# Hand-off of the expert unit tables from the vector engine to the tensor engine in a cross-attention plus routed FFN kernel

A Trainium2 kernel in raw Bass, reviewed for correctness before it was run.

## The reference

~~~python
import numpy as np
import jax
import jax.numpy as jnp
def _softmax(x, axis=-1):
    return jax.nn.softmax(x, axis=axis)
def _gelu(x):
    return jax.nn.gelu(x, approximate=True)
def _silu(x):
    return jax.nn.silu(x)
def _sigmoid(x):
    return jax.nn.sigmoid(x)
def _layernorm(x, axis=-1, eps=1e-05):
    m = jnp.mean(x, axis=axis, keepdims=True)
    v = jnp.var(x, axis=axis, keepdims=True)
    return (x - m) / jnp.sqrt(v + eps)
def _scatter_add(tgt, idx, src, axis=0):
    return tgt.at[idx].add(src)
def _segment_sum(src, seg, n):
    return jax.ops.segment_sum(src, seg, n)
kernel_name = 'mk_xattn_ffn_d1_seqx_r2_80f759'
def setup_inputs(seed: int=0):
    np.random.seed(seed)
    _w = jnp.asarray
    def _rec_inputs():
        import jax
        import jax.numpy as jnp
        _rk = jax.random.key(seed)
        x = -0.000125 + 0.9999 * jax.random.normal(jax.random.fold_in(_rk, 1), (8, 100, 512), jnp.float32)
        _lenS = 100 - jax.random.randint(jax.random.fold_in(_rk, 7), (8,), 0, max(1, 100 // 4) + 1, jnp.int32)
        _lenS2 = 722 - jax.random.randint(jax.random.fold_in(_rk, 8), (8,), 0, max(1, 722 // 4) + 1, jnp.int32)
        _ctx_1024P = jax.random.normal(jax.random.fold_in(_rk, 11), (8, 16, 512), jnp.float32)
        _ctx_1024c = jax.random.dirichlet(jax.random.fold_in(_rk, 511), 0.3 * jnp.ones((16,), jnp.float32), (8, 722))
        _ctx_1024t = jnp.einsum('bsk,bkd->bsd', _ctx_1024c, _ctx_1024P)
        _ctx_1024t = _ctx_1024t * jax.lax.rsqrt(jnp.mean(jnp.square(_ctx_1024t)) + 1e-12) * 0.953939
        ctx_1024 = -1.78809e-06 + 0.0312453 * (_ctx_1024t + 0.3 * jax.random.normal(jax.random.fold_in(_rk, 611), (8, 722, 512), jnp.float32))
        return (x, ctx_1024)
    x, ctx_1024 = _rec_inputs()
    def _L0_xattn_setup():
        import jax, jax.numpy as jnp
        import numpy as np
        E, T, H, F = (16, 1024, 512, 2048)
        key = jax.random.key(seed)
        kx, k1, k2, k3 = jax.random.split(key, 4)
        s = 1.0 / np.sqrt(H)
        return {'x': jax.random.normal(kx, (E, T, H), dtype=jnp.float32), 'w1': jax.random.normal(k1, (E, F, H), dtype=jnp.float32) * s, 'v1': jax.random.normal(k2, (E, F, H), dtype=jnp.float32) * s, 'w2': jax.random.normal(k3, (E, F, H), dtype=jnp.float32) * s}
    _L0_xattn_all = _L0_xattn_setup()
    _L0_xattn_in = {k: v for k, v in _L0_xattn_all.items() if k in ()}
    del _L0_xattn_all
    def _L0_ffn_setup():
        import jax, jax.numpy as jnp
        import numpy as np
        B, S, D, F, E = (2, 1024, 512, 1024, 16)
        key = jax.random.key(seed)
        k = jax.random.split(key, 4)
        scale1 = float(np.sqrt(2.0 / D))
        scale2 = float(np.sqrt(2.0 / F))
        return {'h': jax.random.normal(k[0], (B, S, D), dtype=jnp.float32), 'router_w': jax.random.normal(k[1], (D, E), dtype=jnp.float32) * (1.0 / np.sqrt(D)), 'w1': jax.random.normal(k[2], (E, D, F), dtype=jnp.float32) * scale1, 'b1': jnp.zeros((E, F), dtype=jnp.float32), 'w2': jax.random.normal(k[3], (E, F, D), dtype=jnp.float32) * scale2, 'b2': jnp.zeros((E, D), dtype=jnp.float32)}
    _L0_ffn_all = _L0_ffn_setup()
    _L0_ffn_in = {k: v for k, v in _L0_ffn_all.items() if k in ('router_w', 'w1', 'b1', 'w2', 'b2')}
    del _L0_ffn_all
    return {'x': x, 'ctx_1024': ctx_1024, 'L0_ffn_router_w': _L0_ffn_in['router_w'], 'L0_ffn_w1': _L0_ffn_in['w1'], 'L0_ffn_b1': _L0_ffn_in['b1'], 'L0_ffn_w2': _L0_ffn_in['w2'], 'L0_ffn_b2': _L0_ffn_in['b2']}
def reference(x, ctx_1024, L0_ffn_router_w, L0_ffn_w1, L0_ffn_b1, L0_ffn_w2, L0_ffn_b2):
    import jax
    import jax.numpy as jnp
    def _L0_xattn_ref(x, w1, v1, w2):
        import jax, jax.numpy as jnp
        import numpy as np
        E, T, H, F = (16, 1024, 512, 2048)
        x1 = jnp.einsum('eth,efh->etf', x, w1)
        x2 = jnp.einsum('eth,efh->etf', x, v1)
        h = jax.nn.gelu(x1, approximate=True) * x2
        return jnp.einsum('etf,efh->eth', h, w2)
    def _L0_ffn_ref(h, router_w, w1, b1, w2, b2):
        import jax, jax.numpy as jnp
        import numpy as np
        B, S, D, F, E = (2, 1024, 512, 1024, 16)
        b, s, d = h.shape
        x = h.reshape(-1, d)
        logits = x @ router_w
        assign = jnp.argmax(logits, axis=-1)
        w = jax.nn.sigmoid(jnp.take_along_axis(logits, assign[:, None], axis=1)[:, 0])
        hh = jnp.einsum('nd,edf->nef', x, w1) + b1
        hh = jax.nn.gelu(hh, approximate=False)
        all_out = jnp.einsum('nef,efd->ned', hh, w2) + b2
        out = jnp.take_along_axis(all_out, assign[:, None, None], axis=1)[:, 0, :]
        out = out * w[:, None]
        return out.reshape(b, s, d)
    x = x + _L0_xattn_ref(_layernorm(x, axis=-1), ctx_1024, ctx_1024, ctx_1024)
    x = x + _L0_ffn_ref(_layernorm(x, axis=-1), L0_ffn_router_w, L0_ffn_w1, L0_ffn_b1, L0_ffn_w2, L0_ffn_b2)
    return x
_drawn_inputs = setup_inputs
def setup_inputs(seed=0):
    import zlib
    import numpy as np
    out = dict(_drawn_inputs(seed))
    spreads = {'L0_ffn_b1': (0.0, 0.416), 'L0_ffn_b2': (0.0, 0.407)}
    factors = {}
    for name, (base, spread) in spreads.items():
        noise = np.random.default_rng([zlib.crc32(name.encode()), seed]).standard_normal(out[name].shape)
        drawn = base * np.exp(spread * noise) if base else spread * noise
        out[name] = jnp.asarray(drawn.astype(out[name].dtype))
    for name, factor in factors.items():
        out[name] = (out[name] * factor).astype(out[name].dtype)
    return out
~~~

## The kernel before

This version failed with a data race:

~~~text
RaceCondition: Single-core race (core 0)
READ(starts) without proper synchronization with prior op WRITE(starts) which is DVE instruction #193, but this READ is only synchronized with DVE instructions through #192.
Prior Instruction I-2093 : DVE TensorTensor out=[dt.int32@starts_set:[[16, 1], [1, 16]]] in=[dt.float32@end_f_set:[[16, 1], [1, 16]], dt.int32@n_i_set:[[16, 1], [1, 16]]] op=AluOpType.subtract 
Current Instruction I-745 :  PE TensorLoad out=[R[PE_tmp_load_starts_738]] in=[dt.int32@starts_set:R[PE_tmp_743][[16, 1], [1, 1]], dt.int32@starts_set:R[PE_tpb_base_hi][[16, 1], [1, 1]]] 
~~~

~~~python
from contextlib import ExitStack
import numpy as np
import concourse.bass as bass
from concourse import mybir
F32 = mybir.dt.float32
I32 = mybir.dt.int32
U32 = mybir.dt.uint32
ALU = mybir.AluOpType
ACT = mybir.ActivationFunctionType
AX = mybir.AxisListType
P = 128
NB, T, D, S = 8, 100, 512, 722
E, F = 16, 1024
TOK = NB * T
KD = D // P
KF = F // P
SC = -(-S // P)
CW = [min(P, S - P * c) for c in range(SC)]
HC = SC // 2
SA = HC * P
REST = CW[-1] // 16 * 16
U = 32
Q = P // U
DQ = D // Q
FQ = F // Q
CAP = TOK
PER = CAP // U
NCOL = E * PER
MAXU = E - 1 + -(-(TOK - E + 1) // U)
XW = DQ + 1
ROW = D + Q * XW
SLOTS = 4
XG = 4
EPS = 1e-5
EARLY = ((1, 0), (1, 0), (1, 0), (1, 0), (1, 0), (1, 0), (3, 1), (3, 3))
C_ID, C_NH = 0, P
C_ONE = P + 1
C_TRI = C_ONE + T
C_EM = C_TRI + T
C_Q = C_EM + E
C_UPTO = C_Q + 1
C_J = C_UPTO + E * E
C_ALL = C_J + MAXU + 2
def shape_constants():
    c = np.zeros((P, C_ALL), np.float32)
    p = np.arange(P)
    c[:, C_ID:C_ID + P] = np.eye(P)
    c[:, C_NH] = -0.5
    c[:, C_ONE:C_ONE + T] = 1
    c[:, C_TRI:C_TRI + T] = p[:, None] < np.arange(T)
    c[:, C_EM:C_EM + E] = CAP * (np.arange(E) - E)
    c[:, C_Q] = p // U
    c[:, C_UPTO:C_UPTO + E * E] = (np.arange(E)[:, None] >= np.arange(E)).ravel()
    c[:, C_J:C_J + MAXU + 2] = np.arange(MAXU + 2)
    return c
def build(nc, x, ctx_main, ctx_rest, ctxT_a, ctxT_b, router, w1, b1, w2, b2, consts, tok, no_tok, out):
    rows = nc.dram_tensor("rows", (E * CAP, ROW), F32).ap()
    tok_at = nc.dram_tensor("tok_at", (U, NCOL), U32).ap()
    tok_cells = tok_at.rearrange("t (c o) -> (t c) o", o=1)
    out_q = out.rearrange("b t (q d) -> (b t q) d", q=Q)
    with ExitStack() as stack:
        def sb(name, shape, dt=F32):
            return stack.enter_context(nc.sbuf_tensor(name, shape, dt))
        def sem(name):
            return stack.enter_context(nc.semaphore(name))
        def sems(name, n):
            return [sem(f"{name}{i}") for i in range(n)]
        W1 = sb("W1", [P, SLOTS, KD, F])
        W2 = sb("W2", [P, SLOTS, KF, D])
        con = sb("con", [P, C_ALL])
        rw = sb("rw", [P, KD, E])
        b1s = sb("b1s", [P, E, KF])
        toks = sb("toks", [T, NB], U32)
        ctx0, ctx1 = sb("ctx0", [P, SC * D]), sb("ctx1", [P, SC * D])
        ctxT0, ctxT1 = sb("ctxT0", [P, KD * S]), sb("ctxT1", [P, KD * S])
        cxs = [c[:, :].rearrange("p (c d) -> p c d", c=SC) for c in (ctx0, ctx1)]
        ctxTs = [[c[:, KD * lo:KD * hi].rearrange("p (k s) -> p k s", k=KD) for lo, hi in ((0, SA), (SA, S))]
                 for c in (ctxT0, ctxT1)]
        xin = sb("xin", [T, 3, D])
        xn = sb("xn", [T, D])
        xnT = sb("xnT", [P, KD, T])
        hidT = sb("hidT", [P, SC, T])
        tT = sb("tT", [P, KD, T])
        row = sb("row", [T, 2, ROW])
        bn_x, ag_x, ve_x, rs_x = sb("bn_x", [T, 6]), sb("ag_x", [T, 2]), sb("ve_x", [T, 1]), sb("rs_x", [T, 1])
        bn_t, ag_t, ve_t, rs_t = sb("bn_t", [T, 6]), sb("ag_t", [T, 2]), sb("ve_t", [T, 1]), sb("rs_t", [T, 1])
        top, cand, who, gate = sb("top", [T, 1]), sb("cand", [T, E]), sb("who", [T, 1]), sb("gate", [T, 1])
        hot, hot_sum = sb("hot", [T, E]), sb("hot_sum", [T, E])
        rank_tmp, rank = sb("rank_tmp", [T, E]), sb("rank", [T, 1])
        pos = [sb(f"pos{i}", [T, 1], U32) for i in range(2)]
        cell = [sb(f"cell{i}", [T, 1], U32) for i in range(2)]
        pos_hi, pos_lo = sb("pos_hi", [T, 1], U32), sb("pos_lo", [T, 1], U32)
        n_i, ends, starts = sb("n_i", [1, E], I32), sb("ends", [1, E], I32), sb("starts", [1, E], I32)
        left, end_f = sb("left", [1, E]), sb("end_f", [1, E])
        colof, eof = sb("colof", [1, MAXU + 2], I32), sb("eof", [1, MAXU + 2], I32)
        at_out = sb("at_out", [P, 1], U32)
        used = {0: 0, 1: 0}
        def part2(which, n):
            area, size = ((ctx0, SC * D), (ctxT0, KD * S))[which]
            used[which] += n
            assert used[which] <= size
            return area[:, used[which] - n:used[which]]
        b2s = part2(0, E * DQ).rearrange("p (e d) -> p e d", e=E)
        xg = part2(0, XG * XW).rearrange("p (r d) -> p r d", r=XG)
        curT = part2(0, KD * U).rearrange("p (k t) -> p k t", k=KD)
        h_pre = part2(0, FQ)
        hT = part2(1, KF * U).rearrange("p (c t) -> p c t", c=KF)
        t_in = part2(1, D)[0:U, :]
        y_out = part2(1, DQ)
        prefix = part2(1, E * E)[0:1, :].rearrange("p (e n) -> p e n", e=E)
        done_by = part2(1, (MAXU + 2) * E)[0:1, :].rearrange("p (j e) -> p j e", e=E)
        room_by = part2(1, (MAXU + 2) * E)[0:1, :].rearrange("p (j e) -> p j e", e=E)
        colsum = part2(1, MAXU + 2)[0:1, :]
        expert_f = part2(1, MAXU + 2)[0:1, :]
        id_out = sb("id_out", [P, NCOL], U32)
        ident, neg_half = con[:, C_ID:C_ID + P], con[0:T, C_NH:C_NH + 1]
        ones, tri = con[0:T, C_ONE:C_ONE + T], con[0:T, C_TRI:C_TRI + T]
        e_low = con[0:T, C_EM:C_EM + E]
        quarter = con[:, C_Q:C_Q + 1]
        upto = con[0:1, C_UPTO:C_UPTO + E * E].rearrange("p (e n) -> p e n", e=E)
        unit_no = con[0:1, C_J:C_J + MAXU + 2]
        bank = [stack.enter_context(nc.psum_tensor(f"bank{i}", [P, 512], F32)) for i in range(8)]
        p_xa, p_xb, p_xn, p_t, p_att, p_lg, p_rk, p_y = bank
        p_h, p_hT, p_blk = p_xa, p_xb, p_xn
        s_con0, s_con, s_zero = sem("s_con0"), sem("s_con"), sem("s_zero")
        s_ctxT = [sems(f"s_ctxT{i}_", 2) for i in range(2)]
        s_x, s_ctx = sems("s_x_in", 3), sems("s_ctx", 2)
        s_w1, s_w2 = ([sems(f"{n}_{i}_", 2) for i in range(SLOTS)] for n in ("s_w1", "s_w2"))
        s_b2, s_no_tok = sem("s_b2"), sem("s_no_tok")
        s_row, s_cell, s_id = sems("s_row", 2), sems("s_cell", 2), sem("s_id")
        s_x1ps, s_tps, s_lgps = sems("s_x1ps", 2), sem("s_tps"), sem("s_lgps")
        s_xnps, s_att, s_rkps, s_cntps = sem("s_xnps"), sem("s_att"), sem("s_rkps"), sem("s_cntps")
        s_gelu, s_tT, s_hidT = sems("s_gelu", 2), sem("s_tT"), sems("s_hidT", 2)
        s_tanh, s_xnT = sem("s_tanh"), sem("s_xnT")
        s_bnx, s_agx, s_vex, s_rsx, s_xn = (sem(n) for n in ("s_bnx", "s_agx", "s_vex", "s_rsx", "s_xn"))
        s_bnt, s_agt, s_vet, s_rst, s_t = (sem(n) for n in ("s_bnt", "s_agt", "s_vet", "s_rst", "s_t"))
        s_x2, s_top, s_cand, s_who, s_hot = (sem(n) for n in ("s_x2", "s_top", "s_cand", "s_who", "s_hot"))
        s_sum, s_rank, s_pos, s_bits, s_cellv, s_gate = (
            sem(n) for n in ("s_sum", "s_rank", "s_pos", "s_bits", "s_cellv", "s_gate"))
        s_tab, s_plan, s_idv = sem("s_tab"), sem("s_plan"), sem("s_idv")
        s_tin, s_xg = sem("s_tin"), sem("s_xg")
        s_bps, s_hp, s_hTp, s_y = sem("s_bps"), sem("s_hp"), sem("s_hTp"), sem("s_y")
        s_cur, s_act = sem("s_cur"), sem("s_act")
        s_hc, s_prep, s_hb, s_yo = sem("s_hc"), sem("s_prep"), sem("s_hb"), sem("s_yo")
        s_at_out, s_y_free, s_done = sem("s_at_out"), sem("s_y_free"), sem("s_done")
        s_apart_v, s_apart_p, s_apart_a, s_apart_t = (sem(f"s_apart_{n}") for n in "vpat")
        block = stack.enter_context(nc.Block())
        def units(eng):
            return eng.value_load(ends[0:1, E - 1:E], min_val=E, max_val=MAXU)
        @block.sync
        def _(sp):
            def load_x(b):
                sp.dma_start(xin[:, b % 3, :], x[b]).then_inc(s_x[b % 3], 16)
            def load_ctx(b):
                r = b % 2
                sp.dma_start(cxs[r][:, 0:SC - 1, :], ctx_main[b]).then_inc(s_ctx[r], 16)
                sp.dma_start(cxs[r][0:REST, SC - 1, :], ctx_rest[b, 0:REST]).then_inc(s_ctx[r], 16)
                sp.dma_start(cxs[r][REST:CW[-1], SC - 1, :], ctx_rest[b, REST:CW[-1]]).then_inc(s_ctx[r], 16)
            def load_ctxT(b, part):
                sp.dma_start(ctxTs[b % 2][part], (ctxT_a, ctxT_b)[part][b]).then_inc(s_ctxT[b % 2][part], 16)
            def load_half(dst, src, signals, h):
                n = dst.shape[1] // 2
                sp.dma_start(dst[:, n * h:n * h + n], src[:, n * h:n * h + n]).then_inc(signals[h], 16)
            early_weights = iter([(W[:, e], w[e], signal[e], h) for e in range(SLOTS)
                                  for W, w, signal in ((W1, w1, s_w1), (W2, w2, s_w2)) for h in range(2)])
            def load_weights(n):
                for _ in range(n):
                    load_half(*next(early_weights))
            sp.dma_start(con[:, 0:C_ONE], consts[:, 0:C_ONE]).then_inc(s_con0, 16)
            load_x(0)
            load_ctxT(0, 0)
            load_ctxT(0, 1)
            load_ctx(0)
            sp.dma_start(con[:, C_ONE:C_ALL], consts[:, C_ONE:C_ALL]).then_inc(s_con, 16)
            sp.dma_start(rw[:, :, :], router).then_inc(s_con, 16)
            load_x(1)
            load_ctxT(1, 0)
            load_ctxT(1, 1)
            load_ctx(1)
            sp.dma_start(toks[:, :], tok).then_inc(s_con, 16)
            sp.dma_start(tok_at, no_tok).then_inc(s_no_tok, 16)
            sp.dma_start(b1s[:, :, :], b1).then_inc(s_con, 16)
            load_x(2)
            for b in range(NB):
                if b + 2 < NB:
                    for part in range(2):
                        sp.wait_ge(s_x1ps[part], b + 1)
                        load_ctxT(b + 2, part)
                load_weights(EARLY[b][0])
                if b + 2 < NB:
                    sp.wait_ge(s_att, b + 1)
                    load_ctx(b + 2)
                if b + 3 < NB:
                    sp.wait_ge(s_x2, b + 1)
                    load_x(b + 3)
                load_weights(EARLY[b][1])
                if b == NB - 2:
                    sp.wait_ge(s_att, NB - 1)
                    sp.dma_start(b2s, b2).then_inc(s_b2, 16)
            sp.wait_ge(s_plan, 1)
            with sp.Fori(1, E // SLOTS) as g:
                for s in range(SLOTS):
                    before = sp.value_load(ends[0:1, bass.ds(SLOTS * g + (s - SLOTS), 1)],
                                           min_val=s + 1, max_val=MAXU)
                    one = bass.ds(SLOTS * g + s, 1)
                    first, second = (w[one].rearrange("o p k f -> (o p) k f") for w in (w1, w2))
                    sp.wait_ge(s_hp, before)
                    load_half(W1[:, s], first, s_w1[s], 0)
                    load_half(W1[:, s], first, s_w1[s], 1)
                    sp.wait_ge(s_y, before)
                    load_half(W2[:, s], second, s_w2[s], 0)
                    load_half(W2[:, s], second, s_w2[s], 1)
        @block.tensor
        def _(pe):
            def transpose_rows(src, dst, signal):
                for k in range(KD):
                    last = nc.tensor.transpose(dst[:, T * k:T * k + T], src[:, P * k:P * k + P], ident[0:T, 0:T])
                last.then_inc(signal, 1)
            def x1_products(b, part):
                pe.wait_ge(s_ctxT[b % 2][part], 16 * (b // 2) + 16)
                for c in range(HC):
                    n = CW[HC * part + c]
                    for k in range(KD):
                        last = nc.tensor.matmul((p_xa, p_xb)[part][0:n, T * c:T * c + T],
                                                ctxTs[b % 2][part][:, k, P * c:P * c + n], xnT[:, k, :],
                                                start=(k == 0), stop=(k == KD - 1))
                last.then_inc(s_x1ps[part], 1)
            def attention(b, cs):
                for c in cs:
                    last = nc.tensor.matmul(p_att[0:T, :], hidT[0:CW[c], c, :], cxs[b % 2][0:CW[c], c, :],
                                            start=(c == 0), stop=(c == SC - 1))
                    if c == SC - 1:
                        last.then_inc(s_att, 1)
            def logits(b):
                pe.wait_ge(s_tT, b + 1)
                for k in range(KD):
                    last = nc.tensor.matmul(p_lg[0:T, 0:E], tT[:, k, :], rw[:, k, :],
                                            start=(k == 0), stop=(k == KD - 1))
                last.then_inc(s_lgps, 1)
            def ranks(b):
                pe.wait_ge(s_hot, b + 1)
                pe.wait_ge(s_sum, b + 1)
                nc.tensor.matmul(p_rk[0:T, 0:E], tri, hot[:, :], start=True, stop=False)
                nc.tensor.matmul(p_rk[0:T, 0:E], ones, hot_sum[:, :], start=False, stop=True).then_inc(s_rkps, 1)
            pe.wait_ge(s_con0, 16)
            pe.wait_ge(s_xn, 1)
            transpose_rows(xn, p_xn, s_xnps)
            pe.wait_ge(s_zero, 1)
            for b in range(NB):
                pe.wait_ge(s_xnT, b + 1)
                x1_products(b, 0)
                x1_products(b, 1)
                if b > 0:
                    pe.wait_ge(s_t, b)
                    transpose_rows(row[:, (b - 1) % 2, 0:D], p_t, s_tps)
                if b + 1 < NB:
                    pe.wait_ge(s_xn, b + 2)
                    transpose_rows(xn, p_xn, s_xnps)
                pe.wait_ge(s_hidT[0], b + 1)
                pe.wait_ge(s_ctx[b % 2], 48 * (b // 2) + 48)
                attention(b, [0, 1])
                if b == 1:
                    pe.wait_ge(s_con, 64)
                if b > 0:
                    logits(b - 1)
                attention(b, [2])
                pe.wait_ge(s_hidT[1], b + 1)
                attention(b, [3, 4])
                if b > 0:
                    ranks(b - 1)
                attention(b, [5])
            pe.wait_ge(s_t, NB)
            transpose_rows(row[:, (NB - 1) % 2, 0:D], p_t, s_tps)
            logits(NB - 1)
            ranks(NB - 1)
            pe.wait_ge(s_sum, NB + 1)
            nc.tensor.matmul(p_lg[0:1, 0:E], ones[:, 0:1], hot_sum[:, :], start=True, stop=True).then_inc(s_cntps, 1)
            def transpose_tokens(j):
                pe.wait_ge(s_tin, 16 * j + 16)
                pe.sem_inc(s_apart_t, 1)
                for k in range(KD):
                    last = nc.tensor.transpose(p_blk[:, U * k:U * k + U], t_in[:, P * k:P * k + P], ident[0:U, 0:U])
                last.then_inc(s_bps, 1)
            def first_layer(j, slot, rnd):
                pe.wait_ge(s_cur, j + 1)
                for k in range(KD):
                    if k % 2 == 0:
                        pe.wait_ge(s_w1[slot][k // 2], 16 * rnd + 16)
                    for q in range(Q):
                        last = nc.tensor.matmul(p_h[U * q:U * q + U, 0:FQ], curT[:, k, :],
                                                W1[:, slot, k, FQ * q:FQ * q + FQ],
                                                start=(k == 0), stop=(k == KD - 1), tile_position=(0, U * q))
                last.then_inc(s_hp, 1)
            def second_layer(j, slot, loaded):
                pe.wait_ge(s_yo, j + 2)
                pe.wait_ge(s_act, j + 1)
                for c in range(KF):
                    if c % (KF // 2) == 0:
                        pe.wait_ge(s_w2[slot][c // (KF // 2)], loaded)
                    for q in range(Q):
                        last = nc.tensor.matmul(p_y[U * q:U * q + U, 0:DQ], hT[:, Q * (c % 2) + c // 2, :],
                                                W2[:, slot, c, DQ * q:DQ * q + DQ],
                                                start=(c == 0), stop=(c == KF - 1), tile_position=(0, U * q))
                last.then_inc(s_y, 1)
            def transpose_hidden(j):
                pe.wait_ge(s_hc, j + 1)
                for c in range(2):
                    last = nc.tensor.transpose(p_hT[:, P * c:P * c + P], h_pre[:, P * c:P * c + P], ident)
                last.then_inc(s_hTp, 1)
            transpose_tokens(0)
            pe.wait_ge(s_tab, 6)
            with pe.Fori(0, E // SLOTS) as g:
                for s in range(SLOTS):
                    at = bass.ds(SLOTS * g + s, 1)
                    if s == 0:
                        first = pe.value_load(starts[0:1, at], min_val=0, max_val=MAXU - 1)
                        first_layer(first, s, g)
                        transpose_tokens(first + 1)
                        with pe.If(g > 0):
                            prior = pe.value_load(starts[0:1, at], min_val=SLOTS, max_val=MAXU - 1)
                            second_layer(prior - 1, SLOTS - 1, 16 * g)
                        transpose_hidden(first)
                    else:
                        first = pe.value_load(starts[0:1, at], min_val=s, max_val=MAXU - 1)
                        first_layer(first, s, g)
                        transpose_tokens(first + 1)
                        second_layer(first - 1, s - 1, 16 * g + 16)
                        transpose_hidden(first)
                    end = pe.value_load(ends[0:1, at], min_val=s + 1, max_val=MAXU)
                    with pe.If(end > first + 1):
                        with pe.Fori(first + 1, end) as j:
                            first_layer(j, s, g)
                            transpose_tokens(j + 1)
                            second_layer(j - 1, s, 16 * g + 16)
                            transpose_hidden(j)
            second_layer(units(pe) - 1, SLOTS - 1, 16 * (E // SLOTS))
        @block.scalar
        def _(act):
            def copy_rows(src, dst, wait, signal, b):
                act.wait_ge(wait, b + 1)
                nc.scalar.copy(dst[:, :, :], src[:, 0:KD * T].rearrange("p (k t) -> p k t", k=KD)).then_inc(signal, 1)
            def gelu(b, part):
                act.wait_ge(s_x1ps[part], b + 1)
                if b > 0:
                    act.wait_ge(s_att, b)
                nc.scalar.activation(hidT[:, HC * part:HC * part + HC, :].rearrange("p c t -> p (c t)"),
                                     (p_xa, p_xb)[part][:, 0:HC * T], ACT.Gelu_apprx_tanh).then_inc(s_gelu[part], 1)
            def gate_tanh(b):
                act.wait_ge(s_top, b + 1)
                nc.scalar.activation(gate[:, :], top[:, :], ACT.Tanh, scale=0.5).then_inc(s_tanh, 1)
            copy_rows(p_xn, xnT, s_xnps, s_xnT, 0)
            for b in range(NB):
                gelu(b, 0)
                gelu(b, 1)
                if b > 0:
                    copy_rows(p_t, tT, s_tps, s_tT, b - 1)
                if b + 1 < NB:
                    copy_rows(p_xn, xnT, s_xnps, s_xnT, b + 1)
                if b > 0:
                    gate_tanh(b - 1)
            copy_rows(p_t, tT, s_tps, s_tT, NB - 1)
            gate_tanh(NB - 1)
            def load_t(col):
                act.dma_start(t_in, rows[bass.ds(col * U, U), 0:D]).then_inc(s_tin, 16)
            def load_xg(col, buf):
                act.dma_start(xg[:, bass.ds(buf, 1), :].rearrange("p o d -> p (o d)"),
                              rows[bass.ds(col * U, U), D:ROW].rearrange("t (q d) -> q t d", q=Q)).then_inc(s_xg, 16)
            def copy_tokens(j):
                act.wait_ge(s_bps, j + 1)
                nc.scalar.copy(curT, p_blk[:, 0:KD * U].rearrange("p (k t) -> p k t", k=KD)).then_inc(s_cur, 1)
            for i in range(2):
                act.wait_ge(s_row[i], 16 * (NB // 2))
            act.dma_start(t_in, rows[0:U, 0:D]).then_inc(s_tin, 16)
            act.dma_start(xg[:, 0, :], rows[0:U, D:ROW].rearrange("t (q d) -> q t d", q=Q)).then_inc(s_xg, 16)
            for i in range(2):
                act.wait_ge(s_cell[i], 16 * (NB // 2))
            act.dma_start(id_out[:, :], tok_at.unsqueeze(0).to_broadcast([Q, U, NCOL])).then_inc(s_id, 16)
            copy_tokens(0)
            act.wait_ge(s_plan, 1)
            col = act.value_load(colof[0:1, 1:2], min_val=0, max_val=NCOL - 1)
            load_t(col)
            act.wait_ge(s_xg, 16)
            load_xg(col, 1)
            n = units(act)
            with act.Fori(0, n) as j:
                copy_tokens(j + 1)
                col = act.value_load(colof[0:1, bass.ds(j + 2, 1)], min_val=0, max_val=NCOL - 1)
                load_t(col)
                act.wait_ge(s_xg, 16 * j + 32)
                act.wait_ge(s_yo, j + 1)
                load_xg(col, (j + 2) % XG)
                act.wait_ge(s_hb, j + 1)
                nc.scalar.activation(hT, hT, ACT.Gelu).then_inc(s_act, 1)
            act.wait_ge(s_tin, 16 * n + 32)
            act.sem_inc(s_apart_a, 1)
            act.wait_ge(s_xg, 16 * n + 32)
            act.sem_inc(s_apart_a, 1)
        @block.vector
        def _(dve):
            def apart():
                dve.sem_inc(s_apart_v, 1)
            def norm(b, src, bn, ag, ve, rs, s_bn, s_ag, s_ve, s_rs, dst, signal):
                nc.vector.bn_stats(bn[:, :], src).then_inc(s_bn, 1)
                dve.wait_ge(s_bn, b + 1)
                nc.vector.bn_aggr(ag[:, :], bn[:, :]).then_inc(s_ag, 1)
                dve.wait_ge(s_ag, b + 1)
                nc.vector.tensor_scalar(ve[:, :], ag[:, 1:2], EPS, None, ALU.add).then_inc(s_ve, 1)
                dve.wait_ge(s_rs, b + 1)
                nc.vector.tensor_scalar(dst, src, ag[:, 0:1], rs[:, 0:1], ALU.subtract, ALU.mult).then_inc(signal, 1)
            def norm_x(b):
                dve.wait_ge(s_x[b % 3], 16 * (b // 3) + 16)
                if b > 0:
                    dve.wait_ge(s_xnps, b)
                norm(b, xin[:, b % 3, :], bn_x, ag_x, ve_x, rs_x, s_bnx, s_agx, s_vex, s_rsx, xn[:, :], s_xn)
            def hidden(b, part):
                dve.wait_ge(s_gelu[part], b + 1)
                h = hidT[:, HC * part:HC * part + HC, :].rearrange("p c t -> p (c t)")
                nc.vector.tensor_tensor(h, h, (p_xa, p_xb)[part][:, 0:HC * T], ALU.mult).then_inc(s_hidT[part], 1)
            def residual(b):
                dve.wait_ge(s_att, b + 1)
                if b > 1:
                    dve.wait_ge(s_row[b % 2], 16 * (b // 2))
                xs = row[:, b % 2, D:ROW].rearrange("p (q d) -> p q d", q=Q)[:, :, 0:DQ]
                nc.vector.tensor_tensor(xs, xin[:, b % 3, :].rearrange("p (q d) -> p q d", q=Q),
                                        p_att[0:T, :].rearrange("p (q d) -> p q d", q=Q), ALU.add).then_inc(s_x2, 1)
                dve.wait_ge(s_x2, b + 1)
                if b > 0:
                    dve.wait_ge(s_tps, b)
                norm(b, xs, bn_t, ag_t, ve_t, rs_t, s_bnt, s_agt, s_vet, s_rst,
                     row[:, b % 2, 0:D].rearrange("p (q d) -> p q d", q=Q), s_t)
            def route(b):
                dve.wait_ge(s_lgps, b + 1)
                nc.vector.tensor_reduce(top[:, :], p_lg[0:T, 0:E], AX.X, ALU.max).then_inc(s_top, 1)
                dve.wait_ge(s_top, b + 1)
                nc.vector.scalar_tensor_tensor(out=cand[:, :], in0=p_lg[0:T, 0:E], scalar=top[:, 0:1], in1=e_low,
                                               op0=ALU.is_ge, op1=ALU.mult).then_inc(s_cand, 1)
                dve.wait_ge(s_cand, b + 1)
                nc.vector.tensor_reduce(who[:, :], cand[:, :], AX.X, ALU.min).then_inc(s_who, 1)
                dve.wait_ge(s_who, b + 1)
                nc.vector.tensor_scalar(hot[:, :], e_low, who[:, 0:1], None, ALU.is_equal).then_inc(s_hot, 1)
            def place(b):
                dve.wait_ge(s_rkps, b + 1)
                nc.vector.tensor_tensor_reduce(rank_tmp[:, :], p_rk[0:T, 0:E], hot[:, :], 1.0, 0.0,
                                               ALU.mult, ALU.add, rank[:, :]).then_inc(s_rank, 1)
                nc.vector.tensor_tensor(hot_sum[:, :], hot_sum[:, :], hot[:, :], ALU.add).then_inc(s_sum, 1)
                dve.wait_ge(s_tanh, b + 1)
                gates = row[:, b % 2, D:ROW].rearrange("p (q d) -> p q d", q=Q)[:, :, DQ]
                nc.vector.tensor_scalar(gates, gate[:, 0:1].to_broadcast([T, Q]), 0.5, 0.5, ALU.mult, ALU.add
                                        ).then_inc(s_gate, 1)
                dve.wait_ge(s_rank, b + 1)
                nc.vector.tensor_scalar(pos[b % 2][:, :], rank[:, :], who[:, 0:1], float(E * CAP), ALU.add, ALU.add
                                        ).then_inc(s_pos, 1)
                dve.wait_ge(s_pos, b + 1)
                nc.vector.tensor_scalar(pos_hi[:, :], pos[b % 2][:, :], 5, None, ALU.logical_shift_right)
                nc.vector.tensor_scalar(pos_lo[:, :], pos[b % 2][:, :], U - 1, None, ALU.bitwise_and
                                        ).then_inc(s_bits, 1)
                dve.wait_ge(s_bits, b + 1)
                if b > 1:
                    dve.wait_ge(s_cell[b % 2], 16 * (b // 2))
                nc.vector.scalar_tensor_tensor(out=cell[b % 2][:, :], in0=pos_lo[:, :], scalar=float(NCOL),
                                               in1=pos_hi[:, :], op0=ALU.mult, op1=ALU.add).then_inc(s_cellv, 1)
            nc.vector.memset(p_xb[:, :], 0.0).then_inc(s_zero, 1)
            nc.vector.memset(hot_sum[:, :], 0.0).then_inc(s_sum, 1)
            norm_x(0)
            dve.wait_ge(s_con, 64)
            for b in range(NB):
                hidden(b, 0)
                if b + 1 < NB:
                    norm_x(b + 1)
                hidden(b, 1)
                if b > 0:
                    route(b - 1)
                    place(b - 1)
                residual(b)
            route(NB - 1)
            place(NB - 1)
            dve.wait_ge(s_cntps, 1)
            nc.vector.tensor_scalar(n_i[:, :], p_lg[0:1, 0:E], 1.0, float(U - 1), ALU.max, ALU.add).then_inc(s_tab, 1)
            dve.wait_ge(s_tab, 1)
            nc.vector.tensor_scalar(n_i[:, :], n_i[:, :], 5, None, ALU.logical_shift_right).then_inc(s_tab, 1)
            dve.wait_ge(s_tab, 2)
            nc.vector.tensor_tensor(prefix, n_i[:, :].unsqueeze(1).to_broadcast([1, E, E]), upto, ALU.mult
                                    ).then_inc(s_tab, 1)
            nc.vector.tensor_scalar(left[:, :], n_i[:, :], -1.0, float(PER), ALU.mult, ALU.add).then_inc(s_tab, 1)
            dve.wait_ge(s_tab, 4)
            nc.vector.tensor_reduce(end_f[:, :], prefix, AX.X, ALU.add).then_inc(s_tab, 1)
            dve.wait_ge(s_tab, 5)
            nc.vector.tensor_tensor(done_by, end_f[:, :].unsqueeze(1).to_broadcast([1, MAXU + 2, E]),
                                    unit_no.unsqueeze(2).to_broadcast([1, MAXU + 2, E]), ALU.is_le).then_inc(s_tab, 1)
            nc.vector.tensor_tensor(starts[:, :], end_f[:, :], n_i[:, :], ALU.subtract)
            nc.vector.tensor_copy(ends[:, :], end_f[:, :]).then_inc(s_tab, 1)
            dve.wait_ge(s_tab, 6)
            nc.vector.tensor_tensor(room_by, done_by, left[:, :].unsqueeze(1).to_broadcast([1, MAXU + 2, E]), ALU.mult
                                    ).then_inc(s_tab, 1)
            dve.wait_ge(s_tab, 8)
            nc.vector.tensor_reduce(colsum, room_by, AX.X, ALU.add).then_inc(s_tab, 1)
            dve.wait_ge(s_tab, 9)
            nc.vector.tensor_tensor(colsum, colsum, unit_no, ALU.add).then_inc(s_tab, 1)
            dve.wait_ge(s_tab, 10)
            nc.vector.tensor_scalar(colof[:, :], colsum, float(NCOL - 1), None, ALU.min).then_inc(s_plan, 1)
            nc.vector.tensor_reduce(expert_f, done_by, AX.X, ALU.add).then_inc(s_tab, 1)
            dve.wait_ge(s_tab, 11)
            nc.vector.tensor_copy(eof[:, :], expert_f).then_inc(s_tab, 1)
            dve.sem_inc(s_yo, 2)
            def copy_hidden(j):
                dve.wait_ge(s_hp, j + 1)
                nc.vector.tensor_copy(h_pre, p_h[:, 0:FQ]).then_inc(s_hc, 1)
            def add_b2(j, e):
                dve.wait_ge(s_xg, 16 * j + 16)
                apart()
                at = bass.ds(j % XG, 1) if not isinstance(j, int) else slice(j % XG, j % XG + 1)
                mine = xg[:, at, :].rearrange("p o d -> p (o d)")
                bias = b2s[:, e, :].rearrange("p o d -> p (o d)")
                nc.vector.scalar_tensor_tensor(out=mine[:, 0:DQ], in0=bias, scalar=mine[:, DQ:XW], in1=mine[:, 0:DQ],
                                               op0=ALU.mult, op1=ALU.add).then_inc(s_prep, 1)
            def add_b1(j, e):
                bias = b1s[:, e, :].rearrange("p o c -> p (o c)").unsqueeze(2).to_broadcast([P, KF, U])
                dve.wait_ge(s_hTp, j + 1)
                nc.vector.tensor_tensor(hT, p_hT[:, 0:KF * U].rearrange("p (c t) -> p c t", c=KF), bias, ALU.add
                                        ).then_inc(s_hb, 1)
            def finish(j):
                at = bass.ds(dve.snap(j % XG), 1)
                mine = xg[:, at, :].rearrange("p o d -> p (o d)")
                dve.wait_ge(s_prep, j + 1)
                dve.wait_ge(s_y_free, j + 1)
                dve.wait_ge(s_y, j + 1)
                apart()
                nc.vector.scalar_tensor_tensor(out=y_out, in0=p_y[:, 0:DQ], scalar=mine[:, DQ:XW], in1=mine[:, 0:DQ],
                                               op0=ALU.mult, op1=ALU.add).then_inc(s_yo, 1)
            dve.wait_ge(s_b2, 16)
            dve.wait_ge(s_tab, 12)
            n = units(dve)
            copy_hidden(0)
            add_b2(0, slice(0, 1))
            add_b1(0, slice(0, 1))
            with dve.Fori(1, n) as j:
                e = bass.ds(dve.value_load(eof[0:1, bass.ds(j, 1)], min_val=0, max_val=E - 1), 1)
                copy_hidden(j)
                add_b2(j, e)
                add_b1(j, e)
                finish(j - 1)
            finish(n - 1)
        @block.gpsimd
        def _(pool):
            def apart():
                pool.sem_inc(s_apart_p, 1)
            def inverse_root(b, ve, rs, s_ve, s_rs):
                pool.wait_ge(s_ve, b + 1)
                nc.gpsimd.tensor_tensor(rs[:, :], ve[:, :], neg_half, ALU.pow).then_inc(s_rs, 1)
            def scatter_rows(b):
                if b == 0:
                    pool.wait_ge(s_no_tok, 16)
                pool.wait_ge(s_t, b + 1)
                pool.wait_ge(s_gate, b + 1)
                pool.wait_ge(s_pos, b + 1)
                nc.gpsimd.indirect_dma_start(rows, bass.IndirectOffsetOnAxis(ap=pos[b % 2][:, :], axis=0),
                                             row[:, b % 2, :], None, bounds_check=last_row, oob_is_err=False
                                             ).then_inc(s_row[b % 2], 16)
                pool.wait_ge(s_cellv, b + 1)
                nc.gpsimd.indirect_dma_start(tok_cells, bass.IndirectOffsetOnAxis(ap=cell[b % 2][:, :], axis=0),
                                             toks[:, b:b + 1], None, bounds_check=last_row, oob_is_err=False
                                             ).then_inc(s_cell[b % 2], 16)
            last_row, last_out = pool.to_reg(E * CAP - 1), pool.to_reg(Q * TOK - 1)
            pool.wait_ge(s_con0, 16)
            inverse_root(0, ve_x, rs_x, s_vex, s_rsx)
            for b in range(NB):
                if b + 1 < NB:
                    inverse_root(b + 1, ve_x, rs_x, s_vex, s_rsx)
                inverse_root(b, ve_t, rs_t, s_vet, s_rst)
                if b > 0:
                    scatter_rows(b - 1)
            scatter_rows(NB - 1)
            pool.wait_ge(s_id, 16)
            nc.gpsimd.tensor_scalar(id_out[:, :], id_out[:, :], float(Q), quarter, ALU.mult, ALU.add
                                    ).then_inc(s_idv, 1)
            pool.wait_ge(s_plan, 1)
            pool.wait_ge(s_idv, 1)
            n = units(pool)
            def scatter_out(j, col):
                nc.gpsimd.tensor_copy(at_out[:, :], id_out[:, col]).then_inc(s_at_out, 1)
                pool.sem_inc(s_y_free, 1)
                pool.wait_ge(s_at_out, j + 1)
                pool.wait_ge(s_yo, j + 3)
                apart()
                nc.gpsimd.indirect_dma_start(out_q, bass.IndirectOffsetOnAxis(ap=at_out[:, :], axis=0),
                                             y_out, None, bounds_check=last_out, oob_is_err=False
                                             ).then_inc(s_done, 16)
            scatter_out(0, slice(0, 1))
            with pool.Fori(1, n) as j:
                col = pool.value_load(colof[0:1, bass.ds(j, 1)], min_val=0, max_val=NCOL - 1)
                pool.wait_ge(s_done, 16 * j)
                apart()
                scatter_out(j, bass.ds(col, 1))
            pool.wait_ge(s_done, 16 * n)
def kernel(x, ctx_1024, L0_ffn_router_w, L0_ffn_w1, L0_ffn_b1, L0_ffn_w2, L0_ffn_b2):
    import concourse.bacc as bacc
    from concourse.bass_utils import run_bass_kernel_spmd
    def laid(a, shape, order):
        return np.ascontiguousarray(np.transpose(np.reshape(np.asarray(a), shape), order))
    ctx = np.asarray(ctx_1024)
    full = P * (SC - 1)
    b2_quarters = laid(L0_ffn_b2, (E, Q, DQ), (1, 0, 2))
    arrays = {
        "x": np.ascontiguousarray(x),
        "ctx_main": laid(ctx[:, 0:full], (NB, SC - 1, P, D), (0, 2, 1, 3)),
        "ctx_rest": np.ascontiguousarray(ctx[:, full:S]),
        "ctxT_a": laid(ctx[:, 0:SA], (NB, SA, KD, P), (0, 3, 2, 1)),
        "ctxT_b": laid(ctx[:, SA:S], (NB, S - SA, KD, P), (0, 3, 2, 1)),
        "router": laid(L0_ffn_router_w, (KD, P, E), (1, 0, 2)),
        "w1": laid(L0_ffn_w1, (E, KD, P, F), (0, 2, 1, 3)),
        "b1": laid(L0_ffn_b1, (E, Q, FQ // P, P), (3, 0, 2, 1)).reshape(P, E, KF),
        "w2": laid(L0_ffn_w2, (E, KF, P, D), (0, 2, 1, 3)),
        "b2": np.ascontiguousarray(np.repeat(b2_quarters, U, axis=0)),
        "consts": shape_constants(),
        "tok": np.arange(TOK, dtype=np.uint32).reshape(NB, T).T.copy(),
        "no_tok": np.full((U, NCOL), TOK, np.uint32),
    }
    nc = bacc.Bacc("TRN2", target_bir_lowering=False, num_devices=1)
    args = [nc.dram_tensor(f"in_{n}", a.shape, mybir.dt.from_np(a.dtype), kind="ExternalInput").ap()
            for n, a in arrays.items()]
    out = nc.dram_tensor("out", (NB, T, D), F32, kind="ExternalOutput").ap()
    build(nc, *args, out)
    r = run_bass_kernel_spmd(nc, [{f"in_{n}": a for n, a in arrays.items()}], core_ids=[0])
    return r.results[0]["out"]
~~~

## The change

The kernel runs a gated cross-attention layer, routes each token to one of 16 experts, and then processes each expert's tokens in units of 32. The vector engine turns the expert counts into `starts`, `ends`, `colof` and `eof`. The tensor engine loads `starts` and `ends` into registers to steer its expert loop. The change sets the `s_tab` value for which the tensor engine waits, so that its loop begins once both of its tables are written, while the rest of the plan is still being computed.

~~~diff
--- before.py
+++ after.py
@@ -307,9 +307,9 @@
                 for c in range(2):
                     last = nc.tensor.transpose(p_hT[:, P * c:P * c + P], h_pre[:, P * c:P * c + P], ident)
                 last.then_inc(s_hTp, 1)
             transpose_tokens(0)
-            pe.wait_ge(s_tab, 6)
+            pe.wait_ge(s_tab, 7)
             with pe.Fori(0, E // SLOTS) as g:
                 for s in range(SLOTS):
                     at = bass.ds(SLOTS * g + s, 1)
                     if s == 0:
~~~

## The check

The check is the build for the chip, then a run in the instruction-level simulator with its race detector on. The run must end, and the outputs must be finite and agree with the reference within bounds. The ways it can end:

A. it passes
B. a data race: two accesses to the same memory (SBUF, PSUM or DRAM) that nothing orders, a PSUM bank conflict among them
C. a semaphore race: a wait that different increments can meet, or an increment or clear that is not ordered with a wait and can change what the wait sees
D. deadlock or hang: instructions wait on each other for ever, whether the build finds the cycle, the simulator stops, or the run times out
E. NaN or inf turns up in an output or on the way
F. wrong values: finite, but they differ from the reference by more than the check allows
G. a read of memory that was never written or still holds another tile's data, or an access out of bounds
H. the build refuses the kernel: no space, an operand or instruction that the hardware rules do not allow, or a check of the builder such as low-precision accumulation
I. the chip stops the program with an error

## The review, before the run

**The reported race.** The `s_tab` increments in vector program order are:
- clamp 1, shift 2, `prefix` 3, `left` 4, `end_f` 5, `done_by` 6;
- `starts` none, `ends` 7;
- `room_by` 8, the two `colsum` writes 9 and 10, `expert_f` 11, `eof` 12.

The message says that the old wait reached only DVE #192, which is `done_by`, while `starts` is #193. A value of 7 comes from the `ends` copy, one instruction after `starts`. `pe.wait_ge(s_tab, 7)` therefore covers both tables. Only the vector engine raises `s_tab`, and always in order, so no other increment can meet the wait. The value 7 is reached without any further action by the tensor engine, so the wait cannot hang.

**Other readers of the tables.** SP, ACT and Pool wait on `s_plan`, raised by the `colof` write, which follows `ends`. The vector engine waits for 12 before it reads `ends` and `eof`. Its own waits at 6, 8, 9, 10 and 11 match the count. No table is written again.

**The expert loop, which the earlier run had barely entered:**
- `t_in`: `load_t` for unit j+2 follows `copy_tokens(j+1)`, which waits `s_bps` j+2. Safe.
- `p_blk`: `first_layer(j)` waits `s_cur` j+1 before `transpose_tokens(j+1)` writes it. Safe.
- `curT`: rewritten after `s_bps` j+2, which follows `first_layer(j)` on PE. Safe.
- `p_h`: read by `copy_hidden(j)`; `transpose_hidden(j)` waits `s_hc` before the next `first_layer`. Safe.
- `h_pre`: `add_b1(j-1)` waits `s_hTp` j before `copy_hidden(j)` overwrites it. Safe.
- `p_hT` and `hT`: `second_layer(j-1)` waits `s_act` j, and `add_b1(j)` waits for the transpose that follows it. Safe.
- `p_y`: `s_yo` starts at 2 and `finish(j)` makes it j+3. `second_layer(j)` waits j+2, which is `finish(j-1)`. Safe.
- `xg`: slot (j+2)%4 last held unit j-2, and `s_yo` ≥ j+1 is `finish(j-2)`. The wait `16 * j + 32` leaves no earlier `xg` load in flight. Safe.
- `y_out` and `at_out`: Pool waits `s_done` 16j before the copy and `s_y_free`. Safe.

**Weights.** `EARLY` sums to 16 halves, which is four experts. SP reloads a slot after `s_hp` or `s_y` reaches `ends` of that slot's previous expert. PE waits 16g+16, and 16g for the carried second layer at s = 0. The last second layer waits 64, which is four loads.

**Loop ends.** MAXU is 15 + 25 = 40. ACT makes n+2 loads, which matches `16 * n + 32`. The index j+2 stays at or below 41 of 42 columns. Tracing units 0, 1, 2 and n-1 shows no cyclic wait.

**Aliased space.** The overlays use 2948 of 3072 columns and 2580 of 2888. `b2s` loads after `s_att` 7, the last use of `ctx0`. The PE work on `ctxT0` ends before the tables are written.

**PSUM flags.** The four column tiles use separate 32-partition quadrants. The Trainium skill's "PSUM — Partial Sum Buffer" says that a start flag clears bits per bank and quadrant, so the interleaved groups are independent.

**Layout and numerics.** The order `Q * (c % 2) + c // 2` agrees with the transposed layout and with the `b1` packing. The gate `0.5*tanh(0.5z)+0.5` is the sigmoid. The residual and `gate*b2` are added once.

**Least trust.** Slots of `rows` beyond an expert's count are never written, and the two trailing loads read column 399, which is almost certainly empty. Padding token ids start at 3200, past `last_out`, so those rows are dropped on output. Matmuls and per-partition operations keep bad values in their own token. The transposes must move data rather than sum products with zeros. They are issued as transposes, and unit 0 already took this path before the reported failure, though nothing shows whether that unit had padding. This is the one suspicion that no line of code fully closes.

Chances: A 0.83, B 0.05, C 0.02, D 0.02, E 0.03, F 0.02, G 0.02, H 0.005, I 0.005.

Forecast: A

## The result

The version produced NaN or inf.

~~~text
NonfiniteError: rows has 14848 nan elements, 90.625%
~~~

## The repair

A later version passed the same check. Against the failing version:

~~~diff
--- before.py
+++ after.py
@@ -23,7 +23,7 @@
 Q = P // U
 DQ = D // Q
 FQ = F // Q
-CAP = TOK
+CAP = TOK + U
 PER = CAP // U
 NCOL = E * PER
 MAXU = E - 1 + -(-(TOK - E + 1) // U)
@@ -35,10 +35,13 @@
 EARLY = ((1, 0), (1, 0), (1, 0), (1, 0), (1, 0), (1, 0), (3, 1), (3, 3))
 C_ID, C_NH = 0, P
 C_ONE = P + 1
-C_TRI = C_ONE + T
+C_TRI = C_ONE + P
 C_EM = C_TRI + T
 C_Q = C_EM + E
-C_UPTO = C_Q + 1
+C_PAD = C_Q + 1
+PADS = E // Q
+C_OWN = C_PAD + PADS
+C_UPTO = C_OWN + Q
 C_J = C_UPTO + E * E
 C_ALL = C_J + MAXU + 2
 def shape_constants():
@@ -46,10 +49,12 @@
     p = np.arange(P)
     c[:, C_ID:C_ID + P] = np.eye(P)
     c[:, C_NH] = -0.5
-    c[:, C_ONE:C_ONE + T] = 1
+    c[:, C_ONE:C_ONE + P] = 1
     c[:, C_TRI:C_TRI + T] = p[:, None] < np.arange(T)
     c[:, C_EM:C_EM + E] = CAP * (np.arange(E) - E)
     c[:, C_Q] = p // U
+    c[:, C_PAD:C_PAD + PADS] = CAP * (p[:, None] // U + Q * np.arange(PADS)) + p[:, None] % U
+    c[:, C_OWN:C_OWN + Q] = p[:, None] // U == np.arange(Q)
     c[:, C_UPTO:C_UPTO + E * E] = (np.arange(E)[:, None] >= np.arange(E)).ravel()
     c[:, C_J:C_J + MAXU + 2] = np.arange(MAXU + 2)
     return c
@@ -94,6 +99,8 @@
         left, end_f = sb("left", [1, E]), sb("end_f", [1, E])
         colof, eof = sb("colof", [1, MAXU + 2], I32), sb("eof", [1, MAXU + 2], I32)
         at_out = sb("at_out", [P, 1], U32)
+        pad_of, pad_n = sb("pad_of", [P, PADS, Q])[:, :, :], sb("pad_n", [P, PADS])[:, :]
+        nothing, pad_at = sb("nothing", [P, ROW]), sb("pad_at", [P, PADS], U32)
         used = {0: 0, 1: 0}
         def part2(which, n):
             area, size = ((ctx0, SC * D), (ctxT0, KD * S))[which]
@@ -114,8 +121,9 @@
         expert_f = part2(1, MAXU + 2)[0:1, :]
         id_out = sb("id_out", [P, NCOL], U32)
         ident, neg_half = con[:, C_ID:C_ID + P], con[0:T, C_NH:C_NH + 1]
-        ones, tri = con[0:T, C_ONE:C_ONE + T], con[0:T, C_TRI:C_TRI + T]
+        ones, tri = con[0:T, C_ONE:C_ONE + P], con[0:T, C_TRI:C_TRI + T]
         e_low = con[0:T, C_EM:C_EM + E]
+        pad_low, own = con[:, C_PAD:C_PAD + PADS], con[:, C_OWN:C_OWN + Q]
         quarter = con[:, C_Q:C_Q + 1]
         upto = con[0:1, C_UPTO:C_UPTO + E * E].rearrange("p (e n) -> p e n", e=E)
         unit_no = con[0:1, C_J:C_J + MAXU + 2]
@@ -130,6 +138,7 @@
         s_row, s_cell, s_id = sems("s_row", 2), sems("s_cell", 2), sem("s_id")
         s_x1ps, s_tps, s_lgps = sems("s_x1ps", 2), sem("s_tps"), sem("s_lgps")
         s_xnps, s_att, s_rkps, s_cntps = sem("s_xnps"), sem("s_att"), sem("s_rkps"), sem("s_cntps")
+        s_padv, s_pad_at, s_pad, s_nothing = sem("s_padv"), sem("s_pad_at"), sems("s_pad", PADS), sem("s_nothing")
         s_gelu, s_tT, s_hidT = sems("s_gelu", 2), sem("s_tT"), sems("s_hidT", 2)
         s_tanh, s_xnT = sem("s_tanh"), sem("s_xnT")
         s_bnx, s_agx, s_vex, s_rsx, s_xn = (sem(n) for n in ("s_bnx", "s_agx", "s_vex", "s_rsx", "s_xn"))
@@ -241,7 +250,7 @@
                 pe.wait_ge(s_hot, b + 1)
                 pe.wait_ge(s_sum, b + 1)
                 nc.tensor.matmul(p_rk[0:T, 0:E], tri, hot[:, :], start=True, stop=False)
-                nc.tensor.matmul(p_rk[0:T, 0:E], ones, hot_sum[:, :], start=False, stop=True).then_inc(s_rkps, 1)
+                nc.tensor.matmul(p_rk[0:T, 0:E], ones[:, 0:T], hot_sum[:, :], start=False, stop=True).then_inc(s_rkps, 1)
             pe.wait_ge(s_con0, 16)
             pe.wait_ge(s_xn, 1)
             transpose_rows(xn, p_xn, s_xnps)
@@ -273,8 +282,8 @@
             transpose_rows(row[:, (NB - 1) % 2, 0:D], p_t, s_tps)
             logits(NB - 1)
             ranks(NB - 1)
-            pe.wait_ge(s_sum, NB + 1)
-            nc.tensor.matmul(p_lg[0:1, 0:E], ones[:, 0:1], hot_sum[:, :], start=True, stop=True).then_inc(s_cntps, 1)
+            nc.tensor.matmul(p_lg[:, 0:E], ones, hot_sum[:, :], start=True, stop=False)
+            nc.tensor.matmul(p_lg[:, 0:E], ones, hot[:, :], start=False, stop=True).then_inc(s_cntps, 1)
             def transpose_tokens(j):
                 pe.wait_ge(s_tin, 16 * j + 16)
                 pe.sem_inc(s_apart_t, 1)
@@ -370,12 +379,15 @@
                 nc.scalar.copy(curT, p_blk[:, 0:KD * U].rearrange("p (k t) -> p k t", k=KD)).then_inc(s_cur, 1)
             for i in range(2):
                 act.wait_ge(s_row[i], 16 * (NB // 2))
+            act.wait_ge(s_pad[0], 16)
             act.dma_start(t_in, rows[0:U, 0:D]).then_inc(s_tin, 16)
             act.dma_start(xg[:, 0, :], rows[0:U, D:ROW].rearrange("t (q d) -> q t d", q=Q)).then_inc(s_xg, 16)
             for i in range(2):
                 act.wait_ge(s_cell[i], 16 * (NB // 2))
             act.dma_start(id_out[:, :], tok_at.unsqueeze(0).to_broadcast([Q, U, NCOL])).then_inc(s_id, 16)
             copy_tokens(0)
+            for i in range(1, PADS):
+                act.wait_ge(s_pad[i], 16)
             act.wait_ge(s_plan, 1)
             col = act.value_load(colof[0:1, 1:2], min_val=0, max_val=NCOL - 1)
             load_t(col)
@@ -442,7 +454,8 @@
                 dve.wait_ge(s_rkps, b + 1)
                 nc.vector.tensor_tensor_reduce(rank_tmp[:, :], p_rk[0:T, 0:E], hot[:, :], 1.0, 0.0,
                                                ALU.mult, ALU.add, rank[:, :]).then_inc(s_rank, 1)
-                nc.vector.tensor_tensor(hot_sum[:, :], hot_sum[:, :], hot[:, :], ALU.add).then_inc(s_sum, 1)
+                if b + 1 < NB:
+                    nc.vector.tensor_tensor(hot_sum[:, :], hot_sum[:, :], hot[:, :], ALU.add).then_inc(s_sum, 1)
                 dve.wait_ge(s_tanh, b + 1)
                 gates = row[:, b % 2, D:ROW].rearrange("p (q d) -> p q d", q=Q)[:, :, DQ]
                 nc.vector.tensor_scalar(gates, gate[:, 0:1].to_broadcast([T, Q]), 0.5, 0.5, ALU.mult, ALU.add
@@ -475,6 +488,12 @@
             route(NB - 1)
             place(NB - 1)
             dve.wait_ge(s_cntps, 1)
+            nc.vector.tensor_tensor(pad_of, p_lg[:, 0:E].rearrange("p (i r) -> p i r", r=Q),
+                                    own.unsqueeze(1).to_broadcast([P, PADS, Q]), ALU.mult).then_inc(s_padv, 1)
+            dve.wait_ge(s_padv, 1)
+            nc.vector.tensor_reduce(pad_n, pad_of, AX.X, ALU.add).then_inc(s_padv, 1)
+            dve.wait_ge(s_padv, 2)
+            nc.vector.tensor_tensor(pad_at[:, :], pad_n, pad_low, ALU.add).then_inc(s_pad_at, 1)
             nc.vector.tensor_scalar(n_i[:, :], p_lg[0:1, 0:E], 1.0, float(U - 1), ALU.max, ALU.add).then_inc(s_tab, 1)
             dve.wait_ge(s_tab, 1)
             nc.vector.tensor_scalar(n_i[:, :], n_i[:, :], 5, None, ALU.logical_shift_right).then_inc(s_tab, 1)
@@ -497,7 +516,8 @@
             dve.wait_ge(s_tab, 9)
             nc.vector.tensor_tensor(colsum, colsum, unit_no, ALU.add).then_inc(s_tab, 1)
             dve.wait_ge(s_tab, 10)
-            nc.vector.tensor_scalar(colof[:, :], colsum, float(NCOL - 1), None, ALU.min).then_inc(s_plan, 1)
+            nc.vector.scalar_tensor_tensor(out=colof[:, :], in0=colsum, scalar=float(NCOL), in1=colsum,
+                                           op0=ALU.is_lt, op1=ALU.mult).then_inc(s_plan, 1)
             nc.vector.tensor_reduce(expert_f, done_by, AX.X, ALU.add).then_inc(s_tab, 1)
             dve.wait_ge(s_tab, 11)
             nc.vector.tensor_copy(eof[:, :], expert_f).then_inc(s_tab, 1)
@@ -548,14 +568,15 @@
                 pool.wait_ge(s_ve, b + 1)
                 nc.gpsimd.tensor_tensor(rs[:, :], ve[:, :], neg_half, ALU.pow).then_inc(s_rs, 1)
             def scatter_rows(b):
-                if b == 0:
-                    pool.wait_ge(s_no_tok, 16)
                 pool.wait_ge(s_t, b + 1)
                 pool.wait_ge(s_gate, b + 1)
                 pool.wait_ge(s_pos, b + 1)
                 nc.gpsimd.indirect_dma_start(rows, bass.IndirectOffsetOnAxis(ap=pos[b % 2][:, :], axis=0),
                                              row[:, b % 2, :], None, bounds_check=last_row, oob_is_err=False
                                              ).then_inc(s_row[b % 2], 16)
+            def scatter_tokens(b):
+                if b == 0:
+                    pool.wait_ge(s_no_tok, 16)
                 pool.wait_ge(s_cellv, b + 1)
                 nc.gpsimd.indirect_dma_start(tok_cells, bass.IndirectOffsetOnAxis(ap=cell[b % 2][:, :], axis=0),
                                              toks[:, b:b + 1], None, bounds_check=last_row, oob_is_err=False
@@ -563,13 +584,24 @@
             last_row, last_out = pool.to_reg(E * CAP - 1), pool.to_reg(Q * TOK - 1)
             pool.wait_ge(s_con0, 16)
             inverse_root(0, ve_x, rs_x, s_vex, s_rsx)
+            nc.gpsimd.memset(nothing[:, :], 0.0).then_inc(s_nothing, 1)
             for b in range(NB):
                 if b + 1 < NB:
                     inverse_root(b + 1, ve_x, rs_x, s_vex, s_rsx)
                 inverse_root(b, ve_t, rs_t, s_vet, s_rst)
                 if b > 0:
                     scatter_rows(b - 1)
+                    scatter_tokens(b - 1)
             scatter_rows(NB - 1)
+            pool.wait_ge(s_pad_at, 1)
+            pool.wait_ge(s_nothing, 1)
+            for i in range(PADS):
+                apart()
+                nc.gpsimd.indirect_dma_start(rows, bass.IndirectOffsetOnAxis(ap=pad_at[:, i:i + 1], axis=0),
+                                             nothing[:, :], None, bounds_check=last_row, oob_is_err=False
+                                             ).then_inc(s_pad[i], 16)
+                if i == 0:
+                    scatter_tokens(NB - 1)
             pool.wait_ge(s_id, 16)
             nc.gpsimd.tensor_scalar(id_out[:, :], id_out[:, :], float(Q), quarter, ALU.mult, ALU.add
                                     ).then_inc(s_idv, 1)
~~~

## Which parts matter

Each of these was run through the same check:

- only the part of the repair at lines 26 to 49 (from `CAP = TOK`) of the failing version: produced NaN or inf, as before
- the repair without its part at lines 373 to 445 (from `act.dma_start(t_in, rows[0:U, 0:D]).then_inc(s_tin, 16)`) of the failing version: failed with a data race ("RaceCondition: Single-core race (core 0) / WRITE(hot_sum) without proper synchronization with prior op READ(hot_sum) which is PE instruction #353, but this WRITE is only synchronized with PE instructions through #352. / Prior Instruction I-724 :  PE Matmult out=[dt.float32@bank5_set:[[512, 128], [1, 16]]] in=[dt.float32@hot_sum_set:[[16, 100], [1, 16]], dt.float32@con_set+129:[[680, 100], [1, 128]]] start_tensor_calc=True stop_tensor_calc=False tile_size=(128, 128) tile_position=(0, 0) ")
- the repair without its part at lines 478 to 552 (from `nc.vector.tensor_scalar(n_i[:, :], p_lg[0:1, 0:E], 1.0, float(U - 1), `) of the failing version: deadlocked ("DeadlockException: Deadlock detected! / simulate(): machine quiescent with 6 timeline(s) still parked — deadlock: /   core 0 I-1613: parked on SemWait { wait: SyncWait { sync_type: semaphore, id: 145, ant_name: Some("s_pad0"), wait_mode: sem_ge_imm, wait_value: Some(16), wait_reg: None }, receive_overhead_ns: 4 }")
- the repair without its part at lines 559 to 573 (from `pool.wait_ge(s_cellv, b + 1)`) of the failing version: deadlocked ("DeadlockException: Deadlock detected! / simulate(): machine quiescent with 7 timeline(s) still parked — deadlock: /   core 0 I-1613: parked on SemWait { wait: SyncWait { sync_type: semaphore, id: 145, ant_name: Some("s_pad0"), wait_mode: sem_ge_imm, wait_value: Some(16), wait_reg: None }, receive_overhead_ns: 4 }")

## Why

The DRAM tensor `rows` holds `CAP` rows for each expert, and only `scatter_rows` writes it: one row per token, at the expert's block plus `rank`. Ranks count up from 0, so an expert with n tokens has its first n rows written and nothing after them. The expert loop reads whole units of 32 rows: `act.dma_start(t_in, rows[bass.ds(col * U, U), 0:D])`. Any count that is not a multiple of 32 leaves unwritten rows in the expert's last unit, and the simulator fills those with NaN.

The numbers identify the read. A `t_in` load covers 32 × 512 = 16384 elements, and 14848 / 512 = 29 rows, so 29 of 32 rows (90.625%) were unwritten. An `xg` load has 516 columns, and 29 rows of it would be 14964. The unit thus held three tokens: an expert with a count of 3 modulo 32. A late scatter is excluded, because ACT first waits `act.wait_ge(s_row[i], 16 * (NB // 2))` for both semaphores.

The fault was already in the version before; the changed wait did not cause it. That run stopped at the `starts` race. ACT's load of unit 1 waits for `s_plan`, raised after `s_tab` 10, while PE raced right after 6. Unit 0 is loaded before `transpose_tokens(0)`, which precedes the racing load. So unit 1 or later is the likely place. The changed wait stays in the version that passes.

A second read of the same kind lay ahead. For j = n and n+1, `colsum` is NCOL or more, and `ALU.min` clamps it to column 399. Those rows hold data only if expert 15 has more than 768 tokens. With 768 or fewer, that load is NaN throughout.

The repair cures this by writing the rows. Pool scatters 32 zero rows from `nothing` behind each expert's last token, at `pad_at` = block + count + p % 32, four experts per DMA. The vector engine computes `pad_at` from counts that a 128-wide `ones` now puts on every partition. ACT waits for `s_pad` before loading. The new `colof` line sends the trailing units to column 0, which is written. `CAP = TOK + U` gives the 32 rows room inside the block even at 800 tokens.

The runs of parts show:
- The constants and `CAP` alone still give NaN: room without writes does nothing.
- Without the vector part, by the code, Pool stands at `pool.wait_ge(s_pad_at, 1)`, ahead of its pad scatters. ACT stands at `act.wait_ge(s_pad[0], 16)`, ahead of its first load. ACT waits for Pool, and Pool for an increment that no longer exists.
- Without the Pool part, nothing raises `s_pad0`, and ACT parks at the same wait.
- Without the part at 373 to 445, the vector engine's last `hot_sum` add races with the count matmul. The repair dropped `pe.wait_ge(s_sum, NB + 1)` and counts `hot_sum` plus `hot`, so the guard `if b + 1 < NB` belongs to that rewrite.

Counting in two matmuls and splitting off `scatter_tokens` do not, by the code, bear on the NaN; they let the pad scatter start sooner (not timed).

Not settled: which unit was read, whether the output would have been wrong, and the effect of the new `colof` line or of the `s_pad` waits alone (not run).

## On a chip

Nothing shown says what unwritten DRAM holds on a chip. By the code, the padding rows' own results are dropped, since their ids start at 3200, past `last_out`. Leftover NaN or inf bits could spoil real tokens only if a transpose sums products: the Trainium skill's page "TensorE: Matmul & The Clock Gate" describes it as a matmul with an identity, and does not say whether NaN stays in its own row.

## The review in hindsight

The review found the cause and chose another letter. It wrote that "Slots of `rows` beyond an expert's count are never written" and that the trailing loads read column 399, yet gave E 0.03.

The step that went wrong was to rest on a true statement: "Padding token ids start at 3200, past `last_out`, so those rows are dropped on output." That answers whether those rows reach the output. It does not answer whether NaN turns up on the way, which the check also counts, and here the load of `rows` itself raised the error. The review then argued about transposes, one step too late.

It also cited "unit 0 already took this path before the reported failure", while granting that nothing shows whether that unit had padding. Unit 0 is no evidence for later units: it has no unwritten rows when expert 0 has 32 tokens or more.

Arithmetic on the code would have settled it. The loop always loads units n and n+1, for which `colsum` is at least NCOL, and the clamp sends both to column 399, written only if expert 15 has more than 768 of the 800 tokens. A read of unwritten rows was therefore all but certain for any ordinary routing.

Its account of the changed wait was right, and the later version keeps that wait.

## What to carry to other kernels

When a kernel scatters a data-dependent number of rows into scratch DRAM and reads them back in fixed-size units, list what writes the rows past each count and what any prefetch beyond the last unit reads. Dropping the padded results at the end does not excuse the read: this check stopped at the load. A repaired race may only move the stop, so code behind the old stopping point needs a review as fresh code. If padding is written later by another engine, count its semaphore on both sides, as the two deadlocked partial repairs show.
